# A change to a kernel

A Trainium2 kernel in raw Bass. Each change is traced through the code before it is run; then its result is given, and at the end why.

## The inputs

From the reference program:

~~~python
kernel_name = 'mk_decoder_postln_d2_seqx_r8_577a51'
~~~

The reference program's inputs, by name, type and shape:

~~~text
x: float32 [8, 256, 128]
ctx_1024: float32 [8, 512, 128]
L0_attn_ln_att_g: float32 [128]
L0_attn_ln_att_b: float32 [128]
L0_attn_ln_ffn_g: float32 [128]
L0_attn_ln_ffn_b: float32 [128]
L0_attn_att_time_decay: float32 [128]
L0_attn_att_time_first: float32 [128]
L0_attn_att_mix_k: float32 [128]
L0_attn_att_mix_v: float32 [128]
L0_attn_att_mix_r: float32 [128]
L0_attn_att_wk: float32 [128, 128]
L0_attn_att_wv: float32 [128, 128]
L0_attn_att_wr: float32 [128, 128]
L0_attn_att_wo: float32 [128, 128]
L0_attn_ffn_mix_k: float32 [128]
L0_attn_ffn_mix_r: float32 [128]
L0_attn_ffn_wk: float32 [128, 512]
L0_attn_ffn_wv: float32 [512, 128]
L0_attn_ffn_wr: float32 [128, 128]
L0_xattn_q_w: float32 [128, 128]
L0_xattn_k_w: float32 [128, 128]
L0_xattn_norm_w: float32 [128]
L0_xattn_gate_w: float32 [128, 128]
L0_xattn_gate_b: float32 [128]
L0_ffn_Wr: float32 [8, 128]
L0_ffn_W1: float32 [8, 128, 512]
L0_ffn_b1: float32 [8, 512]
L0_ffn_Wo: float32 [512, 128]
L0_ffn_bo: float32 [128]
L0_ffn_gamma: float32 [128]
L0_ffn_beta: float32 [128]
L1_attn_W_attn: float32 [128, 384]
L1_attn_b_attn: float32 [384]
L1_attn_W_proj: float32 [128, 128]
L1_attn_b_proj: float32 [128]
L1_xattn_Wq: float32 [1024, 128]
L1_xattn_bq: float32 [1024]
L1_xattn_Wk: float32 [1024, 128]
L1_xattn_bk: float32 [1024]
L1_xattn_Wv: float32 [1024, 128]
L1_xattn_bv: float32 [1024]
L1_xattn_Wo: float32 [128, 1024]
L1_ffn_Wr: float32 [128, 8]
L1_ffn_br: float32 [8]
L1_ffn_W1: float32 [8, 128, 512]
L1_ffn_b1: float32 [8, 512]
L1_ffn_W2: float32 [8, 512, 128]
L1_ffn_b2: float32 [8, 128]
~~~

## The kernel

This version passes the check below. Parts that the changes do not touch are left out, as marked.

~~~python
from contextlib import ExitStack
import concourse.bass as bass
from concourse import mybir
F32 = mybir.dt.float32
BF16 = mybir.dt.bfloat16
U32 = mybir.dt.uint32
ALU = mybir.AluOpType
ACT = mybir.ActivationFunctionType
AX = mybir.AxisListType
P = 128
D = 128
BATCH, SEQ, CTX = 8, 256, 512
GROUP = 2
ITERS = BATCH // GROUP
TOK = GROUP * SEQ
TT = TOK // P
# ... lines 17 to 21 left out
E = 8
NH, HD = 16, 8
CB = 8
# ... lines 25 to 39 left out
V_GATEB, V_BV, V_BO, V_BPROJ, V_GAMMA, V_BETA, V_NORMW = range(7)
V_BR = 7 * D
N_ROW = V_BR + E
# ... lines 43 to 52 left out
):
    with ExitStack() as stack:
        def sb(name, shape, dt=F32):
            return stack.enter_context(nc.sbuf_tensor(name, shape, dt))
        def semaphore(name):
# ... lines 58 to 63 left out
        qk_fold = sb("qk_fold", [P, D])
# ... lines 65 to 68 left out
        b1a = sb("b1a", [E, LIN])
        wo0 = sb("wo0", [P, HT, D])
        wattn = sb("wattn", [P, 3 * D])
        wproj = sb("wproj", [P, D])
        xwT = sb("xwT", [P, 4, PAIRS, D])
        wr1 = sb("wr1", [P, E])
        w1b = sb("w1b", [P, E, LIN])
        w2b = sb("w2b", [P, E, HT, D])
        col_rows = sb("col_rows", [N_COL, D])
        cols = sb("cols", [P, N_COL])
        decay_w = sb("decay_w", [P, 1])
        decay_e = sb("decay_e", [P, 1])
# ... lines 81 to 87 stand in the diff
        sparse = sb("sparse", [P, QT * KW], BF16)
        before = sb("before", [P, P], BF16)
        ones_bf = sb("ones_bf", [P, P], BF16)
        ones = sb("ones", [1, P])
        pick = sb("pick", [E, E, P], BF16)
        head_mask = sb("head_mask", [P, NH])
        iota_e = sb("iota_e", [P, E])
        iota_ei = sb("iota_ei", [P, E], mybir.dt.int32)
        iota_c = sb("iota_c", [P, CAP])
        iota_ci = sb("iota_ci", [P, CAP], mybir.dt.int32)
        neg_half = sb("neg_half", [P, TT])
        eps_ln = sb("eps_ln", [P, TT])
        eps_rms = sb("eps_rms", [P, TT])
        eps_post = sb("eps_post", [P, TT])
        arena = sb("arena", [P, 17 * TOK])
        class Carve:
            def __init__(self):
                self.at = 0
            def __call__(self, *shape, parts=P):
                n = 1
                for k in shape:
# ... lines 109 to 112 left out
                if len(shape) == 2:
                    return view.rearrange("p (a b) -> p a b", b=shape[1])
                if len(shape) == 3:
                    return view.rearrange("p (a b c) -> p a b c", b=shape[1], c=shape[2])
# ... lines 117 to 124 left out
        X = sb("X", [P, TT, D])
        Y = sb("Y", [P, TT, D])
        NHAT = sb("NHAT", [P, TT, D])
        XT = sb("XT", [P, TOK])
# ... lines 129 to 150 left out
        lg = sb("lg", [P, TT, E])
# ... lines 152 to 159 left out
        V = sb("V", [P, TT, D])
# ... lines 161 to 163 left out
        XTg = sparse_c(GROUP, NH, CB)
        Vg = sparse_c(GROUP, D)
        G = sparse_c(GROUP, NH, CB)
        GT = sparse_c(GROUP, P)
        Og = sparse_c(GROUP, NH, HD)
        sri_all = sparse_c(NH, TT)
# ... lines 170 to 173 left out
        OT = sb("OT", [P, TOK])
# ... lines 175 to 199 left out
        dT, kS, vS = by_seq(OT[:, :]), by_seq(nT[:, :]), by_seq(flat(V))
# ... lines 201 to 203 left out
        ps = stack.enter_context(nc.psum_tensor("ps", [P, 8, 512], F32))
        def bank(i):
            return ps[:, i, :]
        def tiles(i):
            return ps[:, i, :].rearrange("p (t d) -> p t d", t=TT)
# ... lines 209 to 243 left out
        qkv_ps, qk_ready, v_ready = semaphore("qkv_ps"), semaphore("qk_ready"), semaphore("v_ready")
        qm_ready, s_ps, s_max, s_exp = (semaphore(n) for n in ("qm_ready", "s_ps", "s_max", "s_exp"))
        sT_ps, sT_ready = semaphore("sT_ps"), semaphore("sT_ready")
        xg_ready, g_ready, gT_ps, gT_ready, og_ps = (
            semaphore(n) for n in ("xg_ready", "g_ready", "gT_ps", "gT_ready", "og_ps"))
        so_ps, so_ready = semaphore("so_ps"), semaphore("so_ready")
        oT_ps, oT_ready, proj_ps = semaphore("oT_ps"), semaphore("oT_ready"), semaphore("proj_ps")
# ... lines 251 to 276 left out
        layer_loads = [
            (b1a[:, :], m0_b1), (w1a[:, :, :], m0_w1.rearrange("e c h -> c e h")), (wo0[:, :, :], half(m0_wo, D)),
            (wattn[:, :], a1_w), (wproj[:, :], a1_wp), (wr1[:, :], m1_wr),
# ... lines 280 to 282 left out
        for row, v in ((R_LNG, ln_att_g), (R_LNB, ln_att_b), (R_FLNG, ln_ffn_g), (R_FLNB, ln_ffn_b),
                       (R_DECAY, time_decay), (R_FIRST, time_first), (R_MK, mix_k), (R_MV, mix_v),
                       (R_MR, mix_r), (R_FMK, ffn_mix_k), (R_FMR, ffn_mix_r), (R_NORMW, norm_w)):
            rec_loads.append((col_rows[row:row + 1, :], one_row(v)))
        rec_loads += [
            (col_rows[R_BATT:R_BATT + 2, :], a1_b[0:2 * D].rearrange("(j p) -> j p", p=P)),
            (col_rows[R_BQ:R_BQ + PAIRS, :], x1_bq.rearrange("(j p) -> j p", p=P)),
            (col_rows[R_BK:R_BK + PAIRS, :], x1_bk.rearrange("(j p) -> j p", p=P)),
            (col_rows[R_BV:R_BV + PAIRS, :], x1_bv.rearrange("(j p) -> j p", p=P)),
            (col_rows[R_B1:R_B1 + E * HT, :], m1_b1.rearrange("e (h p) -> (e h) p", p=P)),
            (col_rows[R_B2:R_B2 + E, :], m1_b2),
            (wk[:, :], att_wk), (wv[:, :], att_wv), (wr[:, :], att_wr), (wo[:, :], att_wo),
            (fwk[:, :], ffn_wk), (fwv[:, :, :], half(ffn_wv, D)), (fwr[:, :], ffn_wr),
        ]
# ... lines 297 to 304 stand in the diff
        for w in range(4):
            for g in range(0, PAIRS, 4):
                weight_turns.append(([xw_raw[:, w, g + i, :] for i in range(4)], xwT[:, w, g:g + 4, :]))
# ... lines 308 to 314 stand in the diff
        ctx_v = ctx_in.rearrange("(i b) (t p) d -> i p (b t) d", b=GROUP, p=P)
        def at(view, it):
            if isinstance(it, int):
                return view[it, :, :, :]
            return view[bass.ds(it, 1), :, :, :].squeeze(0)
        block = stack.enter_context(nc.Block())
        @block.sync
        def _(sp):
            def load_x(it):
                sp.dma_start(X0[:, :, :], at(x_v, it)).then_inc(x_loaded, 16)
            def load_ctx(it):
                sp.dma_start(ctx[:, :, :], at(ctx_v, it)).then_inc(ctx_loaded, 16)
            def store(it):
                sp.wait_ge(out_ready, it * GROUP + GROUP)
                sp.dma_start(at(out_v, it), Y[:, :, :]).then_inc(out_stored, 16)
            load_x(0)
            for dst, src in rec_loads:
                sp.dma_start(dst, src).then_inc(rec_loaded, 16)
            for dst, src in loads:
                sp.dma_start(dst, src).then_inc(weights_loaded, 16)
            load_ctx(0)
            for dst, src in layer_loads:
                sp.dma_start(dst, src).then_inc(layers_loaded, 16)
# ... lines 338 to 346 left out
        def _(pe):
            def turn_seq(src, b, seq):
                for t in range(seq * QT, (seq + 1) * QT):
                    last = pe.transpose(ps[:, b, t * P:(t + 1) * P], src[:, t, :], ident[:, :])
                return last
            def turn(src, b):
                for seq in range(GROUP):
                    last = turn_seq(src, b, seq)
                return last
            def turn_x(it, n, layers):
                for seq in range(GROUP):
                    pe.wait_ge(layer_done, it * (LAYERS * GROUP) + (layers - 1) * GROUP + seq + 1)
                    last = turn_seq(X, 0, seq)
                last.then_inc(xT_ps, 1)
                pe.wait_ge(xT_ready, it * 5 + n)
            def token_major(b, lhs, w, row=None):
                for t in range(TT):
                    o = ps[:, b, t * D:(t + 1) * D]
                    if row is not None:
                        pe.matmul(o, ones[0:1, :], row, start=True, stop=False)
                    last = pe.matmul(o, lhs[:, t * P:(t + 1) * P], w, start=row is None, stop=True)
                return last
            def set_up(n):
                if n >= SETUP_BANKS:
                    pe.wait_ge(wT_sb, n - SETUP_BANKS + 1)
                b, i = n % SETUP_BANKS, n - N_TURNS
                if n < N_TURNS:
                    for g, src in enumerate(weight_turns[n][0]):
                        k = src.shape[0]
                        last = pe.transpose(ps[:, b, g * P:g * P + k], src, ident[0:k, 0:k])
# ... lines 377 to 384 stand in the diff
            set_up(0)
            def turn_ctx(n, more_y=None):
                pe.wait_ge(ctx_loaded, n * 16 + 16)
                if more_y is not None:
                    pe.wait_ge(y_ready, more_y * E + E)
                for g in range(2):
                    for i in range(4):
                        last = pe.transpose(ps[:, 2 + g, i * P:(i + 1) * P], ctx[:, 4 * g + i, :], ident[:, :])
                    last.then_inc(ctxT_ps, 1)
            def rec_turn(n, k, b):
                for seq in range(GROUP):
                    pe.wait_ge(xhat_ready, n * (2 * GROUP) + (k - 1) * GROUP + seq + 1)
                    last = turn_seq(NHAT, b, seq)
# ... lines 398 to 402 left out
            def rec_attend(n):
                pe.wait_ge(wkv_ready, n + 1)
                token_major(6, rec[:, :, :].rearrange("p b s -> p (b s)"), wo[:, :]).then_inc(att_ps, 1)
            def rec_widen(n):
# ... lines 407 to 414 left out
                token_major(7, zr[:, :, :].rearrange("p b s -> p (b s)"), fwr[:, :]).then_inc(rf_ps, 1)
# ... lines 416 to 422 left out
            def first_recurrent(n):
# ... lines 424 to 428 left out
                for i in range(1, N_SETUP):
                    set_up(i)
                pe.wait_ge(wT_sb, N_SETUP)
# ... lines 432 to 436 left out
            def memory(it):
                turn_x(it, 1, 1)
                for seq in range(GROUP):
                    pe.wait_ge(nhat_ready, it * GROUP + seq + 1)
                    last = turn_seq(NHAT, 1, seq)
                last.then_inc(nT_ps, 1)
                pe.wait_ge(nT_ready, it + 1)
                pe.matmul(bank(3), qk_fold[:, :], nT[:, :], start=True, stop=True).then_inc(qp_ps, 1)
# ... lines 445 to 476 left out
                token_major(7, XT, gwT[:, :], row_of(V_GATEB)).then_inc(gate_ps, 1)
# ... lines 478 to 483 left out
            def mixture_top1(it):
                turn_x(it, 2, 2)
                for t in range(TT):
                    last = pe.matmul(ps[:, 1, t * E:(t + 1) * E], XT[:, t * P:(t + 1) * P], wr0T[:, :],
# ... lines 488 to 519 left out
            def project_q(it, j, b):
                pe.wait_ge(staged, it * PAIRS + j + 1)
                pe.matmul(bank(b), wq_s[:, :], XT[:, :], start=True, stop=True).then_inc(q_ps, 1)
            def project_k(b, seq):
                pe.matmul(bank(b), wk_s[:, :], ctxT[:, seq * CTX:(seq + 1) * CTX], start=True, stop=True)\
                    .then_inc(k_ps, 1)
            def project_v(j, b, seq):
                for k in range(KT):
                    c = seq * KT + k
                    last = pe.matmul(ps[:, b, k * P:(k + 1) * P], ctxT[:, c * P:(c + 1) * P],
                                     xwT[:, 2, bass.ds(j, 1), :], start=True, stop=True)
                last.then_inc(vx_ps, 1)
            def sparse_attention(it):
# ... lines 533 to 544 stand in the diff
                    for b in range(GROUP):
                        o = 2 * u + b
                        for tq in range(QT):
                            c = tq * KW
                            k0 = b * SEQ + tq * (SEQ - KW)
                            pe.matmul(ps[:, o, c:c + KW], ident_bf[:, :], sparse[:, c:c + KW], start=True, stop=False)
                            last = pe.matmul(ps[:, o, c:c + KW], qm[:, u, b * SEQ + tq * P:b * SEQ + (tq + 1) * P],
                                             kT[:, k0:k0 + KW], start=False, stop=True)
                    last.then_inc(s_ps, 1)
                def turn_probs(hh, u):
                    pe.wait_ge(s_exp, it * NH + 2 * hh + u + 1)
                    pe.wait_ge(so_ready, it * (NH + 1) + 2 * hh + u + 1)
                    for t in range(TT):
# ... lines 558 to 560 left out
                def values(hh, u):
                    h = 2 * hh + u
                    pe.wait_ge(sT_ready, it * NH + h + 1)
                    for t in range(TT):
                        last = pe.matmul(ps[:, 6 + u, t * HD:(t + 1) * HD], spT[:, u, t * P:(t + 1) * P],
                                         V[:, t, bass.ds(h * HD, HD)], start=True, stop=True)
                    last.then_inc(so_ps, 1)
                def two_heads(hh, more):
                    turn_probs(hh, 0)
                    if more:
                        scores(hh + 1, 0)
                    turn_probs(hh, 1)
                    values(hh, 0)
                    if more:
# ... lines 575 to 582 stand in the diff
                two_heads(NH // 2 - 1, False)
                pe.wait_ge(g_ready, it + 1)
                for b in range(GROUP):
                    last = pe.transpose(ps[:, 4, b * P:(b + 1) * P], G[:, b, :, :], ident[:, :])
                last.then_inc(gT_ps, 1)
                pe.wait_ge(gT_ready, it + 1)
                for b in range(GROUP):
                    last = pe.matmul(ps[:, 5, b * D:(b + 1) * D], GT[:, b, :], Vg[:, b, :], start=True, stop=True)
                last.then_inc(og_ps, 1)
# ... lines 592 to 598 stand in the diff
                project_v(0, 4, 0)
                project_v(0, 5, 1)
            def cross_attention(it, more_groups=True):
                turn_x(it, 4, 4)
                def scores(j, u, s):
                    h, t = s // TT, s % TT
                    if s == 0:
                        pe.wait_ge(q_ready, it * PAIRS + j + 1)
                        pe.wait_ge(k_ready, it * (2 * PAIRS) + 2 * j + 1)
                    if s == QT:
                        pe.wait_ge(k_ready, it * (2 * PAIRS) + 2 * j + 2)
                    r = slice(h * DK, (h + 1) * DK)
                    pe.matmul(bank(s % 2), QTs[r, u, t * P:(t + 1) * P],
                              KTs[r, u, (t // QT) * CTX:(t // QT + 1) * CTX], start=True, stop=True).then_inc(c_ps, 1)
# ... lines 613 to 658 left out
                def pair(j, u, first=False, more=True):
                    for s in range(NS):
# ... lines 661 to 663 left out
                        if s + 2 < NS:
                            scores(j, u, s + 2)
                        elif more:
                            scores(j + 1, 1 - u, s + 2 - NS)
# ... lines 668 to 675 left out
                scores(0, 0, 0)
                scores(0, 0, 1)
                pair(0, 0, first=True)
                with pe.Fori(0, PAIRS // 2 - 1) as jj:
                    pair(2 * jj + 1, 1)
                    pair(2 * jj + 2, 0)
                pair(PAIRS - 1, 1, more=False)
                if more_groups:
                    rec_project(it + 1, 1, 7)
                turn_context(PAIRS - 1)
                if more_groups:
                    rec_project(it + 1, 2, 5)
                project_out(PAIRS - 1, 3)
# ... lines 689 to 697 stand in the diff
                    o = ps[:, 2, t * E:(t + 1) * E]
                    if t % QT:
                        pe.matmul(o, ones_bf[:, :], A_bf[:, t - 1, :], start=True, stop=False)
                    last = pe.matmul(o, before[:, :], A_bf[:, t, :], start=(t % QT == 0), stop=True)
                last.then_inc(pos_ps, 1)
                pe.wait_ge(disp_ready, it + 1)
                for b in range(GROUP):
                    for tq in range(QT):
                        t = b * QT + tq
                        last = pe.matmul(ps[:, 3 + b, 0:SLOTS], X[:, t, :], disp[:, t, :], start=(tq == 0),
                                         stop=(tq == QT - 1))
                    last.then_inc(xb_ps, 1)
# ... lines 710 to 764 left out
                mixture_top1(it)
                sparse_attention(it)
                cross_attention(it, more)
                mixture_top2(it, more)
            first_recurrent(0)
            with pe.Fori(0, ITERS - 1) as it:
                group(it)
            group(ITERS - 1, more=False)
        @block.scalar
        def _(act):
            def copy(dst, src):
                return act.activation(dst, src, ACT.Copy)
            def set_up(n):
# ... lines 778 to 784 stand in the diff
                copy(dst, src).then_inc(wT_sb, 1)
            set_up(0)
            act.wait_ge(wT_sb, 1)
            act.activation(decay_e[:, :], col(R_DECAY), ACT.Exp).then_inc(cols_ready, 1)
            act.wait_ge(cols_ready, 5)
            def x_turned(it, n):
                act.wait_ge(xT_ps, it * 5 + n)
                copy(XT[:, :], bank(0)).then_inc(xT_ready, 1)
            def ctx_turned(n):
                for g in range(2):
                    act.wait_ge(ctxT_ps, n * 2 + g + 1)
                    copy(ctxT[:, g * 512:(g + 1) * 512], bank(2 + g)).then_inc(ctxT_ready, 1)
            def rec_turned(n, k, b, scale, shift):
# ... lines 798 to 800 left out
            def rec_projected(n, i):
                act.wait_ge(kvr_ps, n * 3 + i + 1)
                copy((kS, vS)[i][:, :, :], seqs((4, 7)[i])).then_inc(kvr_ready, 1)
# ... lines 804 to 809 left out
            def rec_rectify(n):
# ... lines 811 to 814 left out
                act.activation(rf[:, :, :], tiles(7), ACT.Sigmoid).then_inc(rf_ready, 1)
            def first_recurrent(n):
# ... lines 817 to 822 left out
                for i in range(1, N_SETUP):
# ... lines 824 to 827 left out
            def memory(it):
                for seq in range(GROUP):
                    act.wait_ge(layer_done, it * (LAYERS * GROUP) + seq + 1)
                    for t in range(seq * QT, (seq + 1) * QT):
                        last = act.activation(alpha[:, t, :], X[:, t, :], ACT.Square, scale=float(D) ** -0.5,
# ... lines 833 to 847 left out
                for t in range(TT):
                    n = CTX + (t % QT + 1) * P
                    act.wait_ge(pT_ps, it * TT + t + 1)
                    copy(probT[:, 0, 0:n], psf[:, 4 * 512:4 * 512 + n]).then_inc(pT_ready, 1)
# ... lines 852 to 854 left out
                act.activation(alpha[:, :, :], tiles(7), ACT.Sigmoid).then_inc(alpha_ready, 1)
            def mixture_top1(it):
                x_turned(it, 2)
                act.wait_ge(ohT_ps, it + 1)
                copy(ohT_bf[:, :], ps[0:E, 2, :]).then_inc(ohT_ready, 1)
                copy(ohT[:, :], ps[0:E, 2, :]).then_inc(ohT_ready, 1)
                for h, b in enumerate((5, 6, 7, 0)):
                    act.wait_ge(pre_ps, it * HT + h + 1)
                    act.activation(big[:, h, :], bank(b), ACT.Gelu).then_inc(inter_ready, 1)
            def sparse_attention(it):
                x_turned(it, 3)
                act.wait_ge(qkv_ps, it * 4 + 1)
                act.activation(qT[:, :], bank(1), ACT.Identity, bias=battq_scaled[:, 0:1], scale=float(HD) ** -0.5)\
# ... lines 868 to 875 stand in the diff
                        c = (t % QT) * KW
                        last = act.activation(SP_[:, u, t, :], ps[:, 2 * u + t // QT, c:c + KW], ACT.Exp,
                                              bias=snm[:, u, t:t + 1], accum_out=srs[:, u, t:t + 1])
                    last.then_inc(s_exp, 1)
                def turned(hh, u):
                    act.wait_ge(sT_ps, it * NH + 2 * hh + u + 1)
                    copy(spT[:, u, :], bank(4 + u)).then_inc(sT_ready, 1)
                exps(0, 0)
                exps(0, 1)
                with act.Fori(0, NH // 2 - 1) as hh:
                    turned(hh, 0)
                    turned(hh, 1)
                    exps(hh + 1, 0)
                    exps(hh + 1, 1)
                turned(NH // 2 - 1, 0)
                turned(NH // 2 - 1, 1)
                act.wait_ge(gT_ps, it + 1)
                copy(GT[:, :, :], ps[:, 4, 0:GROUP * P].rearrange("p (b q) -> p b q", b=GROUP)).then_inc(gT_ready, 1)
                act.wait_ge(oT_ps, it + 1)
                copy(OT[:, :], bank(0)).then_inc(oT_ready, 1)
            def cross_attention(it, more_groups=True):
# ... lines 897 to 916 left out
                def pair(j, u, first=False, more=True):
                    for s in range(NS):
# ... lines 919 to 922 left out
                        if s % 2:
                            act.wait_ge(cT_ps, it * (NS * PAIRS) + j * NS + s + 1)
                            copy(cprobT[:, 1, :], bank(3)).then_inc(cT_odd, 1)
# ... lines 926 to 951 left out
            def mixture_top2(it, more=True):
# ... lines 953 to 960 left out
                for b in range(GROUP):
                    act.wait_ge(xb_ps, it * GROUP + b + 1)
                    copy(xb[:, b, :], ps[:, 3 + b, 0:SLOTS]).then_inc(xb_ready, 1)
                act.wait_ge(combT_ps, it + 1)
                for k in range(SB):
                    n = min(P, SLOTS - k * P)
                    last = copy(combT[0:n, k, :], ps[0:n, 5 + k, :])
# ... lines 968 to 988 left out
                for b in range(GROUP):
                    act.wait_ge(ysl_ps, it * GROUP + b + 1)
                    for k in range(SB):
                        n = min(P, SLOTS - k * P)
                        last = copy(ySl[0:n, b, k, :], ps[0:n, b, k * D:(k + 1) * D])
# ... lines 994 to 1005 left out
        def _(pool):
# ... lines 1007 to 1011 left out
            pool.memset(ones[:, :], 1.0)
            pool.memset(pick_f[:, :, :], 0.0)
            pool.memset(head_mask[:, :], 1.0)
# ... lines 1015 to 1030 left out
            select(head_mask[:, :], ALU.is_ge, 0.0, 0, [[-HD, NH]], 1)
            pool.drain()
            select(head_mask[:, :], ALU.is_ge, 0.0, HD - 1, [[HD, NH]], -1)
            for dst, src in ((ident_bf, ident), (causal, causal_f), (before, before_f), (iota_e, iota_ei),
                             (iota_c, iota_ci)):
                pool.tensor_copy(dst[:, :], src[:, :])
# ... lines 1037 to 1039 left out
            def inverse_root(values, eps, with_eps, result, seq):
                r = slice(seq * QT, (seq + 1) * QT)
                pool.tensor_tensor(with_eps[:, r], values[:, r], eps[:, r], ALU.add)
# ... lines 1043 to 1052 left out
            def rec_numerator(n):
                pool.wait_ge(wkv_exp, n * 4 + 2)
                pool.tensor_tensor(b2v[:, :, :], ex[1][:, :, :], vS[:, :, :], ALU.mult).then_inc(b2v_ready, 1)
                pool.wait_ge(wkv_exp, n * 4 + 4)
                pool.tensor_tensor(bv_[:, :, :], ex[3][:, :, :], vS[:, :, :], ALU.mult)
                pool.wait_ge(p_ready, n + 1)
                pool.tensor_tensor(t_num[:, :, :], ex[2][:, :, :], p_num[:, :, 0:SEQ], ALU.mult)
                pool.drain()
                pool.tensor_tensor(t_num[:, :, :], t_num[:, :, :], bv_[:, :, :], ALU.add)
                pool.drain()
                pool.wait_ge(kvr_ready, n * 3 + 3)
                pool.tensor_tensor(t_num[:, :, :], t_num[:, :, :], rS[:, :, :], ALU.mult).then_inc(tnum_ready, 1)
# ... lines 1065 to 1069 left out
            def group(it, more=True):
# ... lines 1071 to 1074 left out
                for t in range(TT):
                    last = pool.tensor_tensor(nTok[:, t, :], NHAT[:, t, :], normw_bc[:, :], ALU.mult)
# ... lines 1077 to 1098 left out
            pool.wait_ge(wT_sb, N_SETUP)
# ... lines 1100 to 1104 left out
        def _(dve):
            def tiles_of(seq):
                return range(seq * QT, (seq + 1) * QT)
            def half_of(view, seq):
                return view[:, seq * QT:(seq + 1) * QT, :]
            def moments(src, seq):
                for t in tiles_of(seq):
                    dve.bn_stats(bn[:, t, :], src[:, t, :])
# ... lines 1113 to 1116 left out
            def normalised(src, dst, seq):
                for t in tiles_of(seq):
                    last = dve.tensor_scalar(dst[:, t, :], src[:, t, :], mv[:, t, 0:1], rstd[:, t:t + 1],
                                             ALU.subtract, ALU.mult)
                return last
            def layer_norm(it, n, prepare, src, dst, done):
                for seq in range(GROUP):
                    prepare(seq)
                    moments(src, seq).then_inc(var_ready, 1)
                for seq in range(GROUP):
                    dve.wait_ge(rstd_ready, it * (LNS * GROUP) + (n - 1) * GROUP + seq + 1)
                    normalised(src, dst, seq).then_inc(done, 1)
            def rec_normalised(n, k, src, dst, done):
                for seq in range(GROUP):
                    dve.wait_ge(rrstd_ready, n * (RNS * GROUP) + (k - 1) * GROUP + seq + 1)
                    normalised(src, dst, seq).then_inc(done, 1)
# ... lines 1133 to 1135 left out
            def token_shift(z, r):
                for b in range(GROUP):
                    last = dve.scalar_tensor_tensor(out=z[:, b, :], in0=dT[:, b, :], scalar=col(r),
                                                    in1=hT[:, b, 0:SEQ], op0=ALU.mult, op1=ALU.add)
# ... lines 1140 to 1146 left out
            dve.tensor_scalar(decay_w[:, :], decay_e[:, :], -1.0, None, ALU.mult).then_inc(cols_ready, 1)
            dve.tensor_scalar(bq_scaled[:, :], cols[:, R_BQ:R_BQ + PAIRS], float(DK) ** -0.5, None, ALU.mult)\
                .then_inc(cols_ready, 1)
            dve.tensor_scalar(battq_scaled[:, :], col(R_BATT), float(HD) ** -0.5, None, ALU.mult)\
                .then_inc(cols_ready, 1)
            dve.drain()
            dve.tensor_scalar(w_bc[:, :], w_bc[:, :], decay_w[:, 0:1], None, ALU.add).then_inc(cols_ready, 1)
# ... lines 1154 to 1158 left out
            def rec_first_normalised(n):
                rec_normalised(n, 1, X0, NHAT, xhat_ready)
# ... lines 1161 to 1167 left out
            def rec_exponents(n):
                dve.wait_ge(kvr_ready, n * 3 + 1)
                for b in range(GROUP):
                    dve.tensor_tensor_scan(o_max[:, b, 1:SEQ + 1], w_bc[:, :], kS[:, b, :], -1e38, ALU.add, ALU.max)
                dve.drain()
                for b in range(GROUP):
                    last = dve.scalar_tensor_tensor(out=ex[0][:, b, :], in0=o_max[:, b, 0:SEQ], scalar=decay_w[:, 0:1],
                                                    in1=o_max[:, b, 1:SEQ + 1], op0=ALU.add, op1=ALU.subtract)
# ... lines 1176 to 1178 left out
                for b in range(GROUP):
                    dve.scalar_tensor_tensor(out=o_new[:, b, :], in0=kS[:, b, :], scalar=col(R_FIRST),
                                             in1=o_max[:, b, 0:SEQ], op0=ALU.add, op1=ALU.max)
# ... lines 1182 to 1184 left out
                dve.scalar_tensor_tensor(out=ex[3][:, :, :], in0=kS[:, :, :], scalar=col(R_FIRST), in1=o_new[:, :, :],
                                         op0=ALU.add, op1=ALU.subtract).then_inc(wkv_arg, 1)
            def rec_wkv(n):
                dve.wait_ge(wkv_exp, n * 4 + 2)
                for b in range(GROUP):
                    dve.tensor_tensor_scan(q_den[:, b, 1:SEQ + 1], ex[0][:, b, :], ex[1][:, b, :], 0.0, ALU.mult, ALU.add)
                dve.wait_ge(b2v_ready, n + 1)
                for b in range(GROUP):
                    last = dve.tensor_tensor_scan(p_num[:, b, 1:SEQ + 1], ex[0][:, b, :], b2v[:, b, :], 0.0,
                                                  ALU.mult, ALU.add)
# ... lines 1195 to 1197 left out
                dve.tensor_tensor(t_den[:, :, :], ex[2][:, :, :], q_den[:, :, 0:SEQ], ALU.mult)
                dve.drain()
                dve.tensor_tensor(t_den[:, :, :], t_den[:, :, :], ex[3][:, :, :], ALU.add)
# ... lines 1201 to 1204 left out
                dve.tensor_tensor(rec[:, :, :], rec[:, :, :], t_num[:, :, :], ALU.mult).then_inc(wkv_ready, 1)
            def rec_second_norm(n):
                dve.wait_ge(att_ps, n + 1)
                for seq in range(GROUP):
                    dve.tensor_tensor(half_of(X1, seq), half_of(X0, seq), half_of(tiles(6), seq), ALU.add)
                    dve.drain()
                    moments(X1, seq).then_inc(rvar_ready, 1)
                rec_normalised(n, 2, X1, NHAT, xhat_ready)
# ... lines 1213 to 1217 left out
            def rec_feed(n, last_use_of_x=None):
                for h in range(HT):
                    dve.wait_ge(kf_relu, n * HT + h + 1)
                    dve.tensor_tensor(big2[:, h, :], big[:, h, :], big[:, h, :], ALU.mult).then_inc(kf_ready, 1)
                dve.tensor_tensor(X1[:, :, :], X1[:, :, :], X0[:, :, :], ALU.add)
                dve.wait_ge(rf_ready, n + 1)
                dve.wait_ge(ffn_ps, n + 1)
                for seq in range(GROUP):
                    h = half_of(rf, seq)
                    dve.tensor_tensor(h, h, half_of(tiles(5), seq), ALU.mult)
                    dve.drain()
                    dve.tensor_tensor(h, h, half_of(X1, seq), ALU.add)
# ... lines 1230 to 1233 left out
                rec_normalised(n, 3, rf, X, layer_done)
# ... lines 1235 to 1244 left out
            def memory(it):
                for seq in range(GROUP):
                    dve.wait_ge(rms_ready, it * GROUP + seq + 1)
                    for t in tiles_of(seq):
                        last = dve.tensor_scalar(NHAT[:, t, :], X[:, t, :], rms_inv[:, t:t + 1], None, ALU.mult)
                    last.then_inc(nhat_ready, 1)
                for t in range(TT):
                    n, lo = CTX + (t % QT + 1) * P, 2 * (t % 2) * 512
                    dve.wait_ge(lg_ps, it * TT + t + 1)
                    dve.tensor_reduce(nmax[:, t:t + 1], psf[:, lo:lo + n], AX.X, ALU.max, negate=True)\
# ... lines 1255 to 1260 left out
                for t in range(TT):
                    dve.scalar_tensor_tensor(out=Y[:, t, :], in0=ps[:, 6, t * D:(t + 1) * D], scalar=rinv[:, t:t + 1],
                                             in1=X[:, t, :], op0=ALU.mult, op1=ALU.subtract)
                dve.drain()
                dve.wait_ge(alpha_ready, it + 1)
                def gated(seq):
                    y = half_of(Y, seq)
                    dve.tensor_tensor(y, y, half_of(alpha, seq), ALU.mult)
                    dve.drain()
                    dve.scalar_tensor_tensor(out=y, in0=half_of(X, seq), scalar=2.0, in1=y, op0=ALU.mult, op1=ALU.add)
                    dve.drain()
                layer_norm(it, 1, gated, Y, X, layer_done)
            def mixture_top1(it):
                dve.wait_ge(route_ps, it + 1)
                dve.tensor_copy(lg[:, :, :], ps[:, 1, 0:TT * E].rearrange("p (t e) -> p t e", t=TT))
                dve.drain()
                for t in range(TT):
                    dve.max(top[:, t, :], lg[:, t, :])
                dve.drain()
                for t in range(TT):
                    dve.max_index(topi[:, t, :], top[:, t, :], lg[:, t, :])
# ... lines 1282 to 1288 left out
                for e in range(E):
                    dve.wait_ge(pick_ps, it * E + e + 1)
                    dve.tensor_tensor(XE[:, e % 2, :], XT[:, :], bank(3 + e % 2), ALU.mult).then_inc(xe_ready, 1)
                for t in range(TT):
                    dve.tensor_tensor(NHAT[:, t, :], X[:, t, :], bo_bc[:, :], ALU.add)
                    dve.tensor_tensor(X1[:, t, :], X[:, t, :], beta_bc[:, :], ALU.add)
                dve.drain()
                dve.wait_ge(moe_ps, it + 1)
                for seq in range(GROUP):
                    dve.tensor_tensor(half_of(Y, seq), half_of(NHAT, seq), half_of(tiles(1), seq), ALU.add)
                    dve.drain()
                    moments(Y, seq).then_inc(var_ready, 1)
                dve.drain()
                for t in range(TT):
                    dve.scalar_tensor_tensor(out=Y[:, t, :], in0=Y[:, t, :], scalar=mv[:, t, 0:1], in1=gamma_bc[:, :],
                                             op0=ALU.subtract, op1=ALU.mult)
                dve.drain()
                def post_normalised(seq):
                    dve.wait_ge(rstd_ready, it * (LNS * GROUP) + GROUP + seq + 1)
                    for t in tiles_of(seq):
                        dve.scalar_tensor_tensor(out=Y[:, t, :], in0=Y[:, t, :], scalar=rstd[:, t:t + 1],
                                                 in1=X1[:, t, :], op0=ALU.mult, op1=ALU.add)
                    dve.drain()
                layer_norm(it, 3, post_normalised, Y, X, layer_done)
            def sparse_attention(it):
                def mask_head(hh, u):
                    dve.tensor_scalar(qm[:, u, :], qT[:, :], head_mask[:, bass.ds(2 * hh + u, 1)], None, ALU.mult)\
                        .then_inc(qm_ready, 1)
                def row_max(hh, u):
                    dve.wait_ge(s_ps, it * NH + 2 * hh + u + 1)
                    dve.tensor_reduce(snm[:, u, :].rearrange("p (b t) -> p b t", b=GROUP),
                                      ps[:, 2 * u:2 * u + 2, 0:QT * KW].rearrange("p b (t k) -> p b t k", t=QT),
                                      AX.X, ALU.max, negate=True).then_inc(s_max, 1)
                def turned(hh, u):
                    dve.wait_ge(sT_ps, it * NH + 2 * hh + u + 1)
# ... lines 1324 to 1327 left out
                    dve.tensor_copy(sri_all[:, bass.ds(2 * hh + u, 1), :], sri[:, u, :].unsqueeze(1))
                def normalise(hh, u):
                    dve.wait_ge(so_ps, it * NH + 2 * hh + u + 1)
                    dve.tensor_tensor(O[:, :, bass.ds((2 * hh + u) * HD, HD)],
                                      ps[:, 6 + u, 0:TT * HD].rearrange("p (t d) -> p t d", t=TT),
                                      sri[:, u, :].unsqueeze(2).to_broadcast([P, TT, HD]), ALU.mult)\
# ... lines 1334 to 1339 left out
                        mask_head(hh + 2, 0)
                    turned(hh, 1)
                    normalise(hh, 0)
                    if more:
                        row_max(hh + 1, 1)
                    if masks:
                        mask_head(hh + 2, 1)
                    normalise(hh, 1)
                dve.wait_ge(xT_ready, it * 5 + 3)
                for b in range(GROUP):
                    last = dve.tensor_copy(XTg[:, b, :, :], XT[:, b * SEQ + P - CB:b * SEQ + P].unsqueeze(1)
                                           .to_broadcast([P, NH, CB]))
                last.then_inc(xg_ready, 1)
# ... lines 1353 to 1370 stand in the diff
                                  .to_broadcast([P, GROUP, NH, HD]), ALU.mult)
                dve.drain()
                second = O[:, :, :].rearrange("p (b t) d -> p b t d", t=QT)[:, :, 1:2, :].rearrange(
                    "p b o d -> p b (o d)")
                dve.tensor_tensor(second, second, Og[:, :, :, :].rearrange("p b h d -> p b (h d)"), ALU.add)\
# ... lines 1376 to 1382 stand in the diff
                def context_values(j, u, b, seq):
                    dve.wait_ge(vx_ps, it * (2 * PAIRS) + 2 * j + seq + 1)
                    dve.tensor_copy(Vx[u][:, seq * KT:(seq + 1) * KT, :], tiles(b)).then_inc(vx_ready, 1)
                def row_max(j, s):
                    dve.wait_ge(c_ps, it * (NS * PAIRS) + j * NS + s + 1)
                    dve.tensor_reduce(nmax[:, s:s + 1], bank(s % 2), AX.X, ALU.max, negate=True)\
                        .then_inc(c_max, 1)
                def turned(j, s):
                    dve.wait_ge(cT_ps, it * (NS * PAIRS) + j * NS + s + 1)
                    dve.tensor_copy(cprobT[:, 0, :], bank(2)).then_inc(cT_even, 1)
                def normalise(j, u):
                    dve.wait_ge(o_ps, it * PAIRS + j + 1)
                    for h in range(2):
                        last = dve.tensor_tensor(
                            Cx[:, :, h * DK:(h + 1) * DK], tiles(4 + u)[:, :, h * DK:(h + 1) * DK],
                            rinv[:, h * TT:(h + 1) * TT].unsqueeze(2).to_broadcast([P, TT, DK]), ALU.mult)
                    last.then_inc(o_ready, 1)
                def add_projected(j, b):
                    dve.wait_ge(wo_ps, it * PAIRS + j + 1)
                    dve.tensor_tensor(X1[:, :, :], X1[:, :, :], tiles(b), ALU.add).then_inc(wo_added, 1)
# ... lines 1403 to 1431 left out
                dve.tensor_copy(X1[:, :, :], X[:, :, :]).then_inc(wo_added, 1)
# ... lines 1433 to 1438 left out
                    pair(2 * jj + 1, 1)
                    pair(2 * jj + 2, 0)
                pair(PAIRS - 1, 1, more=False)
                normalise(PAIRS - 1, 1)
                dve.wait_ge(wo_ps, it * PAIRS + PAIRS)
                def add_last(seq):
                    last = dve.tensor_tensor(half_of(X1, seq), half_of(X1, seq), half_of(tiles(3), seq), ALU.add)
                    if seq == GROUP - 1:
                        last.then_inc(wo_added, 1)
                    dve.drain()
                layer_norm(it, 5, add_last, X1, X, layer_done)
            def mixture_top2(it, more=True):
# ... lines 1451 to 1457 stand in the diff
                dve.drain()
                dve.tensor_tensor(ex1[:, :, :], lg[:, :, :], top[:, :, 0:1].to_broadcast([P, TT, E]), ALU.subtract)\
                    .then_inc(e1_arg, 1)
                for t in range(TT):
                    dve.max_index(topi[:, t, :], top[:, t, :], lg[:, t, :])
                dve.drain()
                dve.tensor_copy(topf[:, :, :], topi[:, :, 0:2])
                dve.drain()
                for t in range(TT):
                    dve.tensor_scalar(A[:, t, :], iota_e[:, :], topf[:, t, 0:1], None, ALU.is_equal)
                    dve.tensor_scalar(onehot[:, t, :], iota_e[:, :], topf[:, t, 1:2], None, ALU.is_equal)
                dve.drain()
                dve.tensor_tensor(A[:, :, :], A[:, :, :], onehot[:, :, :], ALU.add)
# ... lines 1471 to 1473 left out
                dve.tensor_reduce(esum[:, :], ex1[:, :, :], AX.X, ALU.add)
# ... lines 1475 to 1477 left out
                dve.tensor_tensor(ex1[:, :, :], ex1[:, :, :], einv[:, :].unsqueeze(2).to_broadcast([P, TT, E]), ALU.mult)
                dve.wait_ge(pos_ps, it + 1)
                dve.scalar_tensor_tensor(out=posA[:, :, :], in0=ps[:, 2, 0:TT * E].rearrange("p (t e) -> p t e", t=TT),
                                         scalar=1.0, in1=A[:, :, :], op0=ALU.add, op1=ALU.mult)
# ... lines 1482 to 1484 left out
                def per_expert(m, t):
                    return m[:, t, :].unsqueeze(2).to_broadcast([P, E, CAP])
                for t in range(TT):
                    last = dve.tensor_tensor(slots(disp, t), iota_c[:, :].unsqueeze(1).to_broadcast([P, E, CAP]),
# ... lines 1489 to 1491 left out
                for t in range(TT):
                    last = dve.tensor_tensor(slots(comb, t), slots(disp, t), per_expert(ex1, t), ALU.mult)
                last.then_inc(comb_ready, 1)
                def add_mixture():
                    dve.wait_ge(comb_ps, it + 1)
                    dve.tensor_tensor(Y[:, :, :], X[:, :, :], tiles(4), ALU.add)
# ... lines 1498 to 1507 left out
                layer_norm(it, 6, added, Y, Y, out_ready)
# ... lines 1509 to 1529 left out
def kernel(**inputs):
# ... lines 1531 to 1536 left out
    for name in _INS:
        a = _np.ascontiguousarray(inputs[name])
        arrays[f"in_{name}_dram"] = a
        args.append(nc.dram_tensor(f"in_{name}_dram", a.shape, _mybir.dt.from_np(a.dtype), kind="ExternalInput").ap())
# ... lines 1541 to 1544 left out
~~~

## The check

Each version is built for the chip and then run in the instruction-level simulator with its race detector on. The run must end, and the outputs must be finite and agree with the reference within bounds. A version can fail by a data race, a semaphore race, a deadlock, NaN or inf, wrong values, a read of memory that it has not written, or a refusal by the build. The simulator fills memory that was never written with NaN and refuses most reads of bytes that still belong to an earlier tile.

## Change 1, to the kernel above

~~~diff
--- before.py
+++ after.py
@@ -81,7 +81,9 @@
         bq_scaled = sb("bq_scaled", [P, PAIRS])
         battq_scaled = sb("battq_scaled", [P, 1])
         rows = sb("rows", [1, N_ROW])
-        gamma_bc, beta_bc, normw_bc, bo_bc = (sb(n, [P, D]) for n in ("gamma_bc", "beta_bc", "normw_bc", "bo_bc"))
+        gamma_bc, beta_bc, normw_bc, bo_bc, bv_bc, bproj_bc = (
+            sb(n, [P, D]) for n in ("gamma_bc", "beta_bc", "normw_bc", "bo_bc", "bv_bc", "bproj_bc"))
+        br_bc = sb("br_bc", [P, E])
         ident = sb("ident", [P, P])
         ident_bf = sb("ident_bf", [P, P], BF16)
         causal = sb("causal", [P, P], BF16)
@@ -297,8 +299,6 @@
         for i, v in enumerate((gate_b, a1_b[2 * D:3 * D], m0_bo, a1_bp, m0_gamma, m0_beta, norm_w)):
             loads.append((rows[0:1, i * D:(i + 1) * D], one_row(v)))
         loads.append((rows[0:1, V_BR:V_BR + E], one_row(m1_br)))
-        def row_of(i):
-            return rows[0:1, i * D:(i + 1) * D]
         def col(i):
             return cols[:, i:i + 1]
         weight_turns = [([col_rows[:, :]], cols[:, :])]
@@ -308,7 +308,12 @@
         weight_turns.append(([gw_raw[:, :]], gwT[:, :]))
         weight_turns.append(([wr0_raw[:, :]], wr0T[:, :]))
         N_TURNS = len(weight_turns)
-        N_SETUP = N_TURNS + 5
+        def row_of(i):
+            return rows[0:1, i * D:(i + 1) * D]
+        broadcast_rows = [(row_of(i), dst[:, :]) for i, dst in (
+            (V_GAMMA, gamma_bc), (V_BETA, beta_bc), (V_NORMW, normw_bc), (V_BO, bo_bc), (V_BV, bv_bc),
+            (V_BPROJ, bproj_bc))] + [(rows[0:1, V_BR:V_BR + E], br_bc[:, :])]
+        N_SETUP = N_TURNS + 1 + len(broadcast_rows)
         SETUP_BANKS = 4
         x_v = x.rearrange("(i b) (t p) d -> i p (b t) d", b=GROUP, p=P)
         out_v = out.rearrange("(i b) (t p) d -> i p (b t) d", b=GROUP, p=P)
@@ -377,8 +382,8 @@
                 elif i == 0:
                     last = pe.matmul(ps[:, b, 0:D], qw[:, :], kw[:, :], start=True, stop=True)
                 else:
-                    last = pe.matmul(ps[:, b, 0:D], ones[0:1, :], row_of((V_GAMMA, V_BETA, V_NORMW, V_BO)[i - 1]),
-                                     start=True, stop=True)
+                    row = broadcast_rows[i - 1][0]
+                    last = pe.matmul(ps[:, b, 0:row.shape[1]], ones[0:1, :], row, start=True, stop=True)
                 last.then_inc(wT_ps, 1)
             pe.wait_ge(consts_ready, 1)
             pe.wait_ge(rec_loaded, 16 * len(rec_loads))
@@ -533,12 +538,11 @@
                 turn_x(it, 3, 3)
                 pe.matmul(bank(1), wattn[:, 0:D], XT[:, :], start=True, stop=True).then_inc(qkv_ps, 1)
                 pe.matmul(bank(2), wattn[:, D:2 * D], XT[:, :], start=True, stop=True).then_inc(qkv_ps, 1)
-                token_major(3, XT, wattn[:, 2 * D:3 * D], row_of(V_BV)).then_inc(qkv_ps, 1)
+                token_major(3, XT, wattn[:, 2 * D:3 * D]).then_inc(qkv_ps, 1)
                 pe.wait_ge(xg_ready, it + 1)
                 for b in range(GROUP):
-                    o = ps[:, 4, b * D:(b + 1) * D]
-                    pe.matmul(o, ones[0:1, :], row_of(V_BV), start=True, stop=False)
-                    last = pe.matmul(o, XTg[:, b, :, :], wattn[:, 2 * D:3 * D], start=False, stop=True)
+                    last = pe.matmul(ps[:, 4, b * D:(b + 1) * D], XTg[:, b, :, :], wattn[:, 2 * D:3 * D],
+                                     start=True, stop=True)
                 last.then_inc(qkv_ps, 1)
                 def scores(hh, u):
                     pe.wait_ge(qm_ready, it * NH + 2 * hh + u + 1)
@@ -575,8 +579,8 @@
                         scores(hh + 1, 1)
                     values(hh, 1)
                 pe.wait_ge(qk_ready, it * 2 + 2)
+                scores(0, 0)
                 pe.wait_ge(v_ready, it + 1)
-                scores(0, 0)
                 scores(0, 1)
                 with pe.Fori(0, NH // 2 - 1) as hh:
                     two_heads(hh, True)
@@ -592,7 +596,7 @@
                 pe.wait_ge(so_ready, it * (NH + 1) + NH + 3)
                 turn(O, 0).then_inc(oT_ps, 1)
                 pe.wait_ge(oT_ready, it + 1)
-                token_major(1, OT, wproj[:, :], row_of(V_BPROJ)).then_inc(proj_ps, 1)
+                token_major(1, OT, wproj[:, :]).then_inc(proj_ps, 1)
                 pe.wait_ge(staged, it * PAIRS + 1)
                 project_k(6, 0)
                 project_k(3, 1)
@@ -689,9 +693,8 @@
             def mixture_top2(it, more=True):
                 turn_x(it, 5, 5)
                 for t in range(TT):
-                    o = ps[:, 1, t * E:(t + 1) * E]
-                    pe.matmul(o, ones[0:1, :], rows[0:1, V_BR:V_BR + E], start=True, stop=False)
-                    last = pe.matmul(o, XT[:, t * P:(t + 1) * P], wr1[:, :], start=False, stop=True)
+                    last = pe.matmul(ps[:, 1, t * E:(t + 1) * E], XT[:, t * P:(t + 1) * P], wr1[:, :],
+                                     start=True, stop=True)
                 last.then_inc(r1_ps, 1)
                 pe.wait_ge(two_hot, it + 1)
                 for t in range(TT):
@@ -778,7 +781,8 @@
                 act.wait_ge(wT_ps, n + 1)
                 b = n % SETUP_BANKS
                 if n >= N_TURNS:
-                    dst, src = (qk_fold, gamma_bc, beta_bc, normw_bc, bo_bc)[n - N_TURNS][:, :], ps[:, b, 0:D]
+                    dst = qk_fold[:, :] if n == N_TURNS else broadcast_rows[n - N_TURNS - 1][1]
+                    src = ps[:, b, 0:dst.shape[1]]
                 else:
                     srcs, dst = weight_turns[n]
                     src = tiles(b) if len(srcs) == 4 else ps[:, b, 0:srcs[0].shape[0]]
@@ -868,8 +872,6 @@
                     .then_inc(qk_ready, 1)
                 act.wait_ge(qkv_ps, it * 4 + 2)
                 act.activation(kT[:, :], bank(2), ACT.Identity, bias=col(R_BATT + 1)).then_inc(qk_ready, 1)
-                act.wait_ge(qkv_ps, it * 4 + 3)
-                copy(V[:, :, :], tiles(3)).then_inc(v_ready, 1)
                 def exps(hh, u):
                     act.wait_ge(s_max, it * NH + 2 * hh + u + 1)
                     for t in range(TT):
@@ -1353,18 +1355,25 @@
                 dve.wait_ge(qk_ready, it * 2 + 1)
                 mask_head(0, 0)
                 mask_head(0, 1)
+                dve.wait_ge(qkv_ps, it * 4 + 3)
+                dve.tensor_tensor(V[:, :, :], tiles(3), bv_bc[:, :].unsqueeze(1).to_broadcast([P, TT, D]), ALU.add)\
+                    .then_inc(v_ready, 1)
                 dve.wait_ge(qkv_ps, it * 4 + 4)
-                dve.tensor_tensor(Vg[:, :, :].rearrange("p b (h d) -> p b h d", h=NH),
-                                  ps[:, 4, 0:GROUP * D].rearrange("p (b h d) -> p b h d", b=GROUP, h=NH),
-                                  head_mask[:, :].unsqueeze(2).unsqueeze(1).to_broadcast([P, GROUP, NH, HD]), ALU.mult)
+                dve.tensor_tensor(Og[:, :, :, :].rearrange("p b h d -> p b (h d)"),
+                                  ps[:, 4, 0:GROUP * D].rearrange("p (b d) -> p b d", b=GROUP),
+                                  bv_bc[:, :].unsqueeze(1).to_broadcast([P, GROUP, D]), ALU.add)
                 for u in range(2):
                     row_max(0, u)
                     mask_head(1, u)
+                dve.drain()
+                dve.tensor_tensor(Vg[:, :, :].rearrange("p b (h d) -> p b h d", h=NH), Og[:, :, :, :],
+                                  head_mask[:, :].unsqueeze(2).unsqueeze(1).to_broadcast([P, GROUP, NH, HD]), ALU.mult)
                 with dve.Fori(0, NH // 2 - 2) as hh:
                     two_heads(hh, True, True)
                 two_heads(NH // 2 - 2, True, False)
                 two_heads(NH // 2 - 1, False, False)
                 dve.drain().then_inc(g_ready, 1)
+                dve.tensor_tensor(NHAT[:, :, :], X[:, :, :], bproj_bc[:, :].unsqueeze(1).to_broadcast([P, TT, D]), ALU.add)
                 dve.wait_ge(og_ps, it + 1)
                 dve.tensor_tensor(Og[:, :, :, :], ps[:, 5, 0:GROUP * D].rearrange("p (b h d) -> p b h d", b=GROUP, h=NH),
                                   sri_all[:, :, :].rearrange("p h (b t) -> p b h t", t=QT)[:, :, :, 1:2]
@@ -1376,7 +1385,7 @@
                     .then_inc(so_ready, 1)
                 dve.wait_ge(proj_ps, it + 1)
                 def add_attention(seq):
-                    dve.tensor_tensor(half_of(Y, seq), half_of(X, seq), half_of(tiles(1), seq), ALU.add)
+                    dve.tensor_tensor(half_of(Y, seq), half_of(NHAT, seq), half_of(tiles(1), seq), ALU.add)
                     dve.drain()
                 layer_norm(it, 4, add_attention, Y, X, layer_done)
             def cross_attention(it, more_groups=True):
@@ -1451,7 +1460,8 @@
                 if more:
                     rec_exponents(it + 1)
                 dve.wait_ge(r1_ps, it + 1)
-                dve.tensor_copy(lg[:, :, :], ps[:, 1, 0:TT * E].rearrange("p (t e) -> p t e", t=TT))
+                dve.tensor_tensor(lg[:, :, :], ps[:, 1, 0:TT * E].rearrange("p (t e) -> p t e", t=TT),
+                                  br_bc[:, :].unsqueeze(1).to_broadcast([P, TT, E]), ALU.add)
                 dve.drain()
                 for t in range(TT):
                     dve.max(top[:, t, :], lg[:, t, :])
~~~

### Trace

1. The hunks in diff order.
   - New SBUF: `bv_bc`, `bproj_bc` [P, D] and `br_bc` [P, E].
   - `row_of` moves below the turns. `broadcast_rows` has 7 entries, and `N_SETUP` goes from N_TURNS+5 to N_TURNS+8.
   - PE `set_up` takes its rows from that list, banks n % 4.
   - PE sparse: bias matmuls leave banks 3 and 4.
   - PE: `scores(0, 0)` moves above the `v_ready` wait.
   - PE: the bias leaves bank 1 of the projection and bank 1 of the second router.
   - ACT `set_up` destinations follow the list; ACT's V copy and its `qkv_ps` +3 wait go.
   - DVE writes V, writes Og early, drains, then writes Vg. It writes NHAT = X + bproj, and `add_attention` reads NHAT.
   - DVE `lg` becomes an add of bank 1 and `br_bc`.

2. Setup indices. PE at n = N_TURNS has i = 0, the fold. At n = N_TURNS+1, i = 1 takes `broadcast_rows[0]`, gamma. ACT at that n uses `broadcast_rows[n - N_TURNS - 1]`, also entry 0. The last n is N_TURNS+7: PE uses entry 6 and ACT uses entry 6, `br_bc`. PE writes `ps[:, b, 0:8]`, since `row.shape[1]` is E = 8, and ACT reads `0:dst.shape[1]` = 8. Gamma, beta, normw and bo keep their rows; V_BV = 1 and V_BPROJ = 3 index the `enumerate` order of the loads, which has `a1_b[2*D:3*D]` at 1 and `a1_bp` at 3. Both sides agree.

3. Setup waits. Are three more turns counted everywhere? The loops on PE and ACT run `range(1, N_SETUP)`, and PE and the pool wait `wT_sb` for `N_SETUP`. Bank reuse is guarded by `wait_ge(wT_sb, n - SETUP_BANKS + 1)`. The row `m1_br` is in `loads`, the same list that carries the gamma row. The load wait stands in left-out lines, but it had to cover the other `rows` entries too. Python scope: `row_of` is now defined before `broadcast_rows` and before the PE block; the printed lines between its old and new places do not call it.

4. Are the new broadcasts visible to DVE before its reads? ACT writes them with `wT_sb` increments. PE waits `wT_sb` ≥ N_SETUP in `first_recurrent`, then issues the later matmuls whose `qkv_ps`, `proj_ps` and `r1_ps` increments DVE waits on. `bv_bc` is read after `qkv_ps` +3 and `br_bc` after `r1_ps`. `bproj_bc` is read after the head loops, hence after many PE increments. That chain closes it.

5. PE order in sparse attention, it = 0. PE issues `qkv_ps` 1, 2, 3, waits `xg_ready` 1, and issues `qkv_ps` 4. It then waits `qk_ready` 2 and runs `scores(0, 0)`, which writes banks 0 and 1 (o = 2u + b). Is bank 1 free? Its reader is ACT's qT activation, the first `qk_ready`. Bank 0's reader is the XT copy, covered by `xT_ready`. Bank 2's reader is kT, the second `qk_ready`. `scores(0, 1)` writes banks 2 and 3, and bank 3's reader is now the DVE V add, which increments `v_ready`; PE waits for that before `scores(0, 1)`. So while DVE reads bank 3, PE can touch only banks 0, 1 and 4. No bank is shared.

6. Could DVE and PE wait on each other? DVE raises `xg_ready`, waits `qk_ready` 1 (ACT, fed by `qkv_ps` 1), masks heads 0 and 1, waits `qkv_ps` 3 and writes V, waits `qkv_ps` 4 and writes Og, then `row_max(0, 0)` waits `s_ps` 1. PE reaches that without `v_ready`, and reaches `s_ps` 2 with it; both `v_ready` and the two `qm_ready` increments precede in DVE's queue. For it = 3 the values are `qkv_ps` 15 and 16, `v_ready` 4: one V increment per group as before. No cycle.

7. Bank 4. DVE reads it for Og; PE next writes it in `turn_probs(0, 0)`, which waits `s_exp` 1. That needs `s_max` 1 from `row_max(0, 0)`, queued on DVE after the Og add. The Trainium skill gives VectorE a strict FIFO whose next op starts only after the pipeline empties. An order of reads before that increment therefore holds.

8. Og and Vg. Og is written, then `row_max`, `mask_head` for both u, then `dve.drain()`, then Vg is read from Og. The drain settles the same-engine read-after-write hazard. Og is rewritten after `og_ps`, many instructions and a `dve.drain().then_inc(g_ready, 1)` later. Vg is written before that `g_ready`, and PE reads Vg only after `g_ready` and `gT_ready`. Does Og's earlier write hit another view in `arena`? XTg, Vg, G, GT, Og and sri_all come from one carver, so they are disjoint. PE's reads of top1 buffers ended before `moe_ps`. The other carve offsets are left out; no printed line shows a live tenant.

9. V also serves as `vS`. ACT writes it in `rec_projected`; the pool reads it for `b2v` and `bv_`, finishing before `tnum_ready`, whose product DVE uses in `rec_wkv`. DVE's V write comes later in its queue. PE's `values` reads V after `v_ready`. ACT's next `vS` write waits `kvr_ps`, raised by PE after those reads. The writer changed engine but every neighbour stays ordered.

10. NHAT. Its new write follows the g_ready drain. In the group before this write, Pool and PE reads of NHAT belong to `memory`, and top1 already overwrote it with X + bo. Could a recurrent NHAT for it+1 be pending? Printed PE `sparse_attention` contains no `rec_turn`, and DVE's contains no `rec_first_normalised`; `rec_project(it + 1, ...)` appears in cross attention, later. A drain stands between Og's rewrite and its use, so NHAT is settled before `add_attention` reads it after `proj_ps`. X is stable until layer norm 4.

11. Values and operands. V, the gathered V, the projection and the router logits each receive their bias once, since each matmul group now begins with `start=True` on its own columns. (XTg·W + bv)·mask equals the old masked sum. Each new DVE add has one PSUM input and one SBUF broadcast, and shapes [P,4,128], [P,2,128], [P,4,8] match. The multiply uses two SBUF inputs starting at partition 0. SBUF grows by 1056 bytes per partition; the total cannot be formed.

12. No fault follows from the printed lines. The riskiest accesses are DVE's bank 3 read against `scores(0, 1)`, closed by `pe.wait_ge(v_ready, it + 1)`, and the early Og write, whose arena neighbours are partly unseen. A pass is forecast.

Verdict before the run: it passes the check (chance of passing: 90 in 100).

### Result

The version passed the check.

## Why change 1 passed

A near version failed with a data race:

~~~text
RaceCondition: Single-core race (core 0)
READ(arena) without proper synchronization with prior op WRITE(arena) which is DVE instruction #180, but this READ is only synchronized with DVE instructions through #179.
Prior Instruction I-4644 : DVE TensorTensor wait:S[qkv_ps]>=R[DVE_tmp_4462] out=[dt.float32@arena_set+4160:[[8704, 128], [1, 256]]] in=[dt.float32@ps_set+2048:[[4096, 128], [1, 256]], dt.float32@bv_bc_set:[[128, 128], [0, 2], [1, 128]]] op=AluOpType.add 
[cut]
~~~

From that version to this one:

~~~diff
--- before.py
+++ after.py
@@ -1366,4 +1366,5 @@
                     row_max(0, u)
                     mask_head(1, u)
+                dve.drain()
                 dve.tensor_tensor(Vg[:, :, :].rearrange("p b (h d) -> p b h d", h=NH), Og[:, :, :, :],
                                   head_mask[:, :].unsqueeze(2).unsqueeze(1).to_broadcast([P, GROUP, NH, HD]), ALU.mult)
~~~

The easiest place to break was the new two-step path to `Vg`. DVE adds `bv_bc` to PSUM bank 4 and writes the sum into `Og`, then a later DVE multiply reads `Og` to fill `Vg`. In between stand only two `row_max` and two `mask_head` calls, none of which waits for that write to complete. The added `dve.drain()` does.

The near version lacks only that line. Its message names the write: I-4644, DVE #180, an add into `arena` from `ps` and `bv_bc`, 256 elements per partition, which is the `Og` add. A READ of `arena` was synchronized with DVE only through #179. The message cuts off the reader; it is likely the `Vg` multiply, the next printed read of `Og`.

The deciding rule comes from the message: queue order alone does not order a DVE read after a DVE write. The Trainium skill's VectorE page agrees that such a read-after-write is unsafe back to back, but measured that one intervening DVE op removes the stale read. Four stand here, so the checker is stricter than that measurement; the near version on a chip is not run.

PSUM bank 3 holds through `pe.wait_ge(v_ready, it + 1)` before `scores(0, 1)`.

The trace in hindsight. The forecast was right. Step 8 decided it: it paired the `Og` write with the `Vg` read and named `dve.drain()` between them, exactly the line the near version lacks.

Step 7 is false where it says VectorE's "next op starts only after the pipeline empties". The Trainium skill's VectorE page adds that a next op that is not held starts earlier. The printed order still places the bank 4 read before `row_max(0, 0)` in the queue, and the run accepted it.

Step 8 left the other carve offsets to left-out lines; the pass settles for the simulator that the early `Og` write overlaps no live tenant. Step 3 leaned on a left-out load wait, also accepted by the run. Step 12 ranked the bank 3 read and the `Og` neighbours as the risks instead of the drained read.

Step 11 is false where it says each new DVE add has one PSUM input: the add into `NHAT` reads `X` and `bproj_bc`, both in SBUF. Both tiles span all P = 128 partitions and so start at the same one, and the slip changes nothing in the forecast.

To carry over. When a change splits one VectorE instruction into a write to a scratch buffer and a later VectorE read of it, look for a drain or a completion wait between the two, even if other VectorE instructions stand between them.
